# A change to a kernel

A Trainium2 kernel in raw Bass. Each change is traced through the code before it is run; then its result is given, and at the end why.

## The inputs

From the reference program:

~~~python
kernel_name = 'mk_gnn_preln_d2_gnn_r8_1e4cef'
~~~

The reference program's inputs, by name, type and shape:

~~~text
x: float32 [12500, 256]
src: int32 [212500]
dst: int32 [212500]
edge_type_16: int32 [212500]
edge_weight1: float32 [212500, 1]
L0_gnn_Wq: float32 [256, 256]
L0_gnn_bq: float32 [256]
L0_gnn_Wk: float32 [256, 256]
L0_gnn_bk: float32 [256]
L0_gnn_Wv: float32 [256, 256]
L0_gnn_bv: float32 [256]
L0_gnn_Wo: float32 [256, 256]
L0_gnn_bo: float32 [256]
L1_gnn_weight: float32 [16, 256, 256]
L1_gnn_gate_weight: float32 [16, 256, 1]
~~~

## The kernel

This version passes the check below. Parts that the changes do not touch are left out, as marked.

~~~python
import concourse.bass as bass
from concourse import mybir
from contextlib import ExitStack
F32 = mybir.dt.float32
F32R = mybir.dt.float32r
BF16 = mybir.dt.bfloat16
I32 = mybir.dt.int32
ALU = mybir.AluOpType
ACT = mybir.ActivationFunctionType
AX = mybir.AxisListType
P = 128
D = 256
C = D // P
H = 8
HD = D // H
R = 16
N = 12500
E = 212500
B = 14
PAIRS = B // 2
RING = 3
BLOCKS = -(-E // (P * B))
FULL = E // (P * B)
TAIL = E - FULL * P * B
TAIL_P, TAIL_B = TAIL // B, TAIL % B
TILES = -(-N // P)
# ... lines 27 to 31 left out
NEG = -3e38
# ... lines 33 to 55 left out
def build(nc, x, src, dst, etype, eweight, wq, bq, wk, bk, wv, bv, wo, bo, wrel, wgate, out):
# ... lines 57 to 64 left out
    run_flags = dram("run_flags", [BLOCKS, 2 * P], F32)
    max_rows = dram("max_rows", [N + P, H], F32)
    acc_rows = dram("acc_rows", [N + P, D], F32)
    with ExitStack() as whole:
        def keep(name, shape, dt):
            return whole.enter_context(nc.sbuf_tensor(name, shape, dt))
# ... lines 71 to 73 left out
        iota_col = keep("iota_col", [P, 1], F32)
        eps = keep("eps", [P, 1], F32)
        src_idx = keep("src_idx", [P, BLOCKS, B], I32)
        msg_idx = keep("msg_idx", [P, BLOCKS, B], I32)
        weight = keep("weight", [P, BLOCKS, B], F32)
        local = keep("local", [P, BLOCKS, B], F32)
        new_run = keep("new_run", [P, BLOCKS, B], F32)
        not_first = keep("not_first", [P, BLOCKS, B], F32)
        not_last = keep("not_last", [P, BLOCKS, B], F32)
        base = keep("base", [P, BLOCKS], I32)
        low_base = keep("low_base", [P, BLOCKS], I32)
        low_local = keep("low_local", [P, BLOCKS, B], F32)
        low_shift = keep("low_shift", [P, BLOCKS], F32)
        is_last = keep("is_last", [P, BLOCKS], F32)
        irregular = keep("irregular", [P, 1], I32)
        carry_row = keep("carry_row", [P, BLOCKS], F32)
# ... lines 90 to 94 left out
        attend_any(nc, any_sems, q_rows, kv_rows, agg_rows, max_rows, irregular, ident, iota_row, iota_col, src_idx, local, base)
        messages(nc, x, agg_rows, wo, bo, wrel, wgate, x1_rows, msg_rows, ident, eps)
        collect(nc, msg_rows, x1_rows, iota_row, msg_idx, weight, low_base, low_local, low_shift, out)
        collect_any(nc, any_sems, msg_rows, x1_rows, acc_rows, irregular, ident, iota_row, iota_col, msg_idx, weight, local,
                    base, out)
def project(nc, x, src, dst, etype, eweight, wq, bq, wk, bk, wv, bv, q_rows, kv_rows, run_flags, local_rows, ident,
            iota_row, iota_col, eps, src_idx, msg_idx, weight, local, new_run, not_first, not_last, base, low_base, low_local, low_shift,
            is_last, carry_row, irregular):
    with ExitStack() as ctx:
# ... lines 104 to 107 left out
        def sem(name):
            return ctx.enter_context(nc.semaphore(name))
        w_all = sb("w_all", [P, C, 3 * D])
        w_hi = sb("wp_hi", [P, C, 3 * D], F32R)
        w_lo = sb("wp_lo", [P, C, 3 * D], F32R)
# ... lines 113 to 123 left out
        h_hi = sb("hp_hi", [P, 2, C, P], F32R)
        h_lo = sb("hp_lo", [P, 2, C, P], F32R)
# ... lines 126 to 131 left out
        dst_i = sb("dst_i", [P, BLOCKS, B], I32)
        type_i = sb("type_i", [P, BLOCKS, B], I32)
        dst_f = sb("dst_f", [P, BLOCKS, B])
        lasts = sb("lasts", [P, BLOCKS])
        before = sb("before", [P, BLOCKS])
        flags = sb("flags", [P, BLOCKS, 2])
        sel = sb("sel", [P, 2, P])
        ends = sb("ends", [P, 2, BLOCKS])
        first_f = sb("first_f", [P, BLOCKS])
        low_first = sb("low_first", [P, BLOCKS])
        tmp = sb("tmp", [P, BLOCKS])
        tmp2 = sb("tmp2", [P, BLOCKS])
        zeros = sb("zeros", [P, 2 * D])
        all_ones = sb("all_ones", [P, P])
        steps = sb("steps", [P, BLOCKS, B])
        faults = sb("faults", [P, BLOCKS, B])
        fault = sb("fault", [P, 2])
        fault_max = sb("fault_max", [P, 1])
        hT_ps = [ps(f"hT_ps{i}", [P, C, P]) for i in range(2)]
        kv_ps = [ps(f"kv_ps{i}", [P, 2 * D]) for i in range(2)]
        q_ps = [ps(f"q_ps{i}", [P, D]) for i in range(2)]
        ends_ps = ps("ends_ps", [P, 2, BLOCKS])
        fault_ps = ps("fault_ps", [P, 2])
# ... lines 155 to 158 left out
        lists_in = sem("lists_in")
# ... lines 160 to 163 left out
        w_hi_got, w_lo_got = sem("wp_hi_got"), sem("wp_lo_got")
        q_put, mm_done, kv_got, q_got = sem("q_put"), sem("mm_done"), sem("kv_got"), sem("q_got")
        hi_got, lo_got = sem("hi_got"), sem("lo_got")
        rows_set, rows_in, first_got, rows_got, rows_out = (sem("rows_set"), sem("rows_in"), sem("first_row_got"),
# ... lines 168 to 173 stand in the diff
                                                                sem("flags_got"), sem("flags_out"))
        block = ctx.enter_context(nc.Block())
        @block.sync
        def _(sp):
            for c in range(C):
# ... lines 179 to 192 left out
            sp.dma_start(q_rows[N:N + P, :], zeros[:, :]).then_inc(zeros_out, 16)
# ... lines 194 to 198 left out
            for i in range(4, TILES):
# ... lines 200 to 206 left out
        def _(pool):
            pool.iota(iota_row[:, :], [[1, P]], base=0, channel_multiplier=0,
                      allow_small_or_imprecise_dtypes=True).then_inc(consts, 1)
            pool.iota(iota_col[:, :], [[0, 1]], base=0, channel_multiplier=1,
                      allow_small_or_imprecise_dtypes=True).then_inc(consts, 1)
            def store(j, u):
                i = 2 * j + u
                if isinstance(i, int) and i == TILES - 1:
                    pool.wait_ge(kv_out[1 - u], 16 * (TILES // 2))
                    pool.wait_ge(q_out[1 - u], 16 * (TILES // 2))
                wait(pool, kv_got, i + 1)
# ... lines 218 to 232 stand in the diff
            act.wait_ge(lists_set, 4)
            for tile, flat in ((dst_i, dst), (src_idx, src), (type_i, etype), (weight, eweight)):
                blocks = flat[0:FULL * P * B].rearrange("(s p b) -> p s b", p=P, b=B)
                act.dma_start(tile[:, 0:FULL, :], blocks).then_inc(lists_in, 16)
                tail = flat[FULL * P * B:FULL * P * B + TAIL_P * B].rearrange("(p b) -> p b", b=B)
                act.dma_start(tile[0:TAIL_P, FULL, :], tail).then_inc(lists_in, 16)
                if TAIL_B:
                    rest = flat[E - TAIL_B:E].rearrange("(p b) -> p b", p=1)
                    act.dma_start(tile[TAIL_P:TAIL_P + 1, FULL, 0:TAIL_B], rest).then_inc(lists_in, 16)
# ... lines 242 to 249 left out
            def high_part(i, u):
                act.wait_ge(hT_put, i + 1)
                wait(act, mm_done, i - 1)
                nc.scalar.copy(h_hi[:, u, :, :], hT_ps[u][:, :, :]).then_inc(h_hi_got, 1)
            act.wait_ge(weights_in, 16 * (3 * C + 3))
            for c in range(C):
                nc.scalar.copy(heads_apart(w_hi[:, c, 0:2 * D]), heads_inside(w_all[:, c, 0:2 * D])).then_inc(w_hi_got, 1)
                nc.scalar.copy(w_hi[:, c, 2 * D:3 * D], w_all[:, c, 2 * D:3 * D]).then_inc(w_hi_got, 1)
# ... lines 258 to 260 left out
            def body(j, u):
                i = 2 * j + u
                if not (isinstance(i, int) and i == TILES - 1):
                    high_part(i + 1, 1 - u)
                if not (isinstance(i, int) and i >= TILES - 2):
# ... lines 266 to 269 left out
                nc.scalar.copy(q2[:, u, 0:D], qf[:, u, :]).then_inc(hi_got, 1)
            rounds(act, body, TILES, 2)
        @block.tensor
        def _(pe):
            pe.wait_ge(consts, 4)
            def transposes(i, u):
                pe.wait_ge(h_got, i + 1)
                wait(pe, h_lo_got, i - 1)
                for c in range(C):
                    last = nc.tensor.transpose(hT_ps[u][:, c, :], ht[:, u, c * P:(c + 1) * P], ident[:, :])
                last.then_inc(hT_put, 1)
            def split_products(out, u, c, cols, start, stop):
                nc.tensor.matmul(out, h_hi[:, u, c, :], w_hi[:, c, cols], start=start, stop=False)
                nc.tensor.matmul(out, h_hi[:, u, c, :], w_lo[:, c, cols], start=False, stop=False)
# ... lines 284 to 291 stand in the diff
                split_products(q_ps[u][:, :], u, 0, slice(0, D), True, False)
# ... lines 293 to 308 stand in the diff
            nc.vector.memset(zeros[:, :], 0.0).then_inc(zeros_set, 1)
            nc.vector.memset(dst_rows[:, :], PAD_NODE).then_inc(rows_set, 1)
            nc.vector.memset(dst_i[:, :, :], PAD_NODE).then_inc(lists_set, 1)
            nc.vector.memset(src_idx[:, :, :], 0).then_inc(lists_set, 1)
            nc.vector.memset(type_i[:, :, :], 0).then_inc(lists_set, 1)
            nc.vector.memset(weight[:, :, :], 0.0).then_inc(lists_set, 1)
            dve.wait_ge(consts, 3)
            nc.vector.tensor_scalar(ident[:, :], iota_row[:, :], iota_col[:, 0:1], None,
                                    ALU.is_equal).then_inc(consts, 1)
            dve.wait_ge(weights_in, 16 * (3 * C + 3))
            nc.vector.tensor_scalar(heads_apart(b_q[:, :]), heads_inside(b_q_in[:, :]), HD ** -0.5, None, ALU.mult
# ... lines 320 to 328 left out
            def affine(i, u):
                dve.wait_ge(std_got, i + 1)
                wait(dve, h_got, i - 1)
                nc.vector.reciprocal(rstd[:, u:u + 1], std[:, u:u + 1]).then_inc(rstd_got, 1)
                dve.wait_ge(rstd_got, i + 1)
                nc.vector.scalar_tensor_tensor(shift[:, u:u + 1], mv[:, u, 0:1], -1.0, rstd[:, u:u + 1], ALU.mult,
                                               ALU.mult).then_inc(shift_got, 1)
            def low_part(i, u):
                dve.wait_ge(h_hi_got, i + 1)
                wait(dve, mm_done, i - 1)
                nc.vector.tensor_tensor(h_lo[:, u, :, :], hT_ps[u][:, :, :], h_hi[:, u, :, :].bitcast(F32),
                                        ALU.subtract).then_inc(h_lo_got, 1)
            dve.wait_ge(w_hi_got, 2 * C)
            for c in range(C):
                nc.vector.tensor_tensor(heads_apart(w_lo[:, c, 0:2 * D]), heads_inside(w_all[:, c, 0:2 * D]),
                                        heads_apart(w_hi[:, c, 0:2 * D].bitcast(F32)), ALU.subtract).then_inc(w_lo_got, 1)
                nc.vector.tensor_tensor(w_lo[:, c, 2 * D:3 * D], w_all[:, c, 2 * D:3 * D],
                                        w_hi[:, c, 2 * D:3 * D].bitcast(F32), ALU.subtract).then_inc(w_lo_got, 1)
            moments(0, 0, 0)
            affine(0, 0)
# ... lines 349 to 367 stand in the diff
                nc.vector.tensor_tensor(kv[:, u, :], kv_ps[u][:, :], b_kv[:, :], ALU.add).then_inc(kv_got, 1)
                dve.wait_ge(hi_got, i + 1)
                nc.vector.tensor_tensor(q2[:, u, D:2 * D], qf[:, u, :], q2[:, u, 0:D].bitcast(F32),
                                        ALU.subtract).then_inc(lo_got, 1)
                if i == 8:
                    dve.wait_ge(rows_in, 32)
                    nc.vector.tensor_scalar(first_row[:, :], dst_rows[:, 0:1], float(N), None, ALU.min
                                            ).then_inc(first_got, 1)
# ... lines 376 to 452 stand in the diff
        def sb(name, shape, dt=F32):
            return ctx.enter_context(nc.sbuf_tensor(name, shape, dt))
        def ps(name, shape, dt=F32):
            return ctx.enter_context(nc.psum_tensor(name, shape, dt))
        def sem(name):
            return ctx.enter_context(nc.semaphore(name))
# ... lines 459 to 509 left out
        def _(sp):
# ... lines 511 to 518 left out
            def loads(i):
# ... lines 520 to 530 left out
                sp.dma_start(list_flags[v][:, 0:2 * P],
                             run_flags[i:i + 1, :].broadcast_to([H, 2 * P])).then_inc(flags_in[v], 16)
# ... lines 533 to 554 left out
        def _(dve):
            nc.vector.memset(one[:, :], 1.0).then_inc(tables_set, 1)
            nc.vector.memset(starts[:, :], NEG).then_inc(tables_set, 1)
            for v in range(2):
                nc.vector.memset(list_flags[v][:, :], NEG).then_inc(tables_set, 1)
            nc.vector.memset(list_fwd[:, :, :], 0.0).then_inc(tables_set, 1)
            nc.vector.tensor_scalar(minus_row[:, :], iota_col[:, :], -1.0, None, ALU.mult).then_inc(tables_set, 1)
            dve.wait_ge(tables_set, TABLES)
            def product(i, g):
# ... lines 564 to 570 left out
                nc.vector.tensor_tensor(k, k, qe_ps[g % 2][:, 0:QG[g], :], ALU.mult).then_inc(prod_got, 1)
            def run_maxima(i):
                u = i % RING
                dve.wait_ge(prod_got, len(QG) * (i + 1))
                nc.vector.tensor_reduce(score[:, :, :], kv[u][:, :, 0:D].rearrange("p t (h d) -> p h t d", h=H), AX.X,
                                        ALU.add).then_inc(score_got, 1)
# ... lines 577 to 582 left out
                nc.vector.tensor_tensor_scan(run_max[:, ::-1], starts[:, 1:H * B + 1][:, ::-1], run_fwd[:, ::-1], 0.0,
                                             ALU.add, ALU.max).then_inc(run_got, 1)
            def borders(i):
# ... lines 586 to 588 left out
                ends = ends_max[:, :, :].rearrange("h p j -> h (p j)")
                nc.vector.tensor_tensor_scan(list_fwd[:, v, :], list_flags[v][:, 0:2 * P], ends,
                                             list_fwd[:, 1 - v, 2 * P - 1:2 * P], ALU.add, ALU.max).then_inc(lfwd_got, 1)
                lmax = list_max[:, :, :].rearrange("h p j -> h (p j)")
                dve.wait_ge(lfwd_got, i + 1)
                nc.vector.tensor_tensor_scan(lmax[:, ::-1], list_flags[v][:, 1:2 * P + 1][:, ::-1],
                                             list_fwd[:, v, ::-1], 0.0, ALU.add, ALU.max).then_inc(lmax_got, 1)
                dve.wait_ge(lmax_got, i + 1)
                nc.vector.tensor_scalar(drop[:, :], list_fwd[:, 1 - v, 2 * P - 1:2 * P],
                                        list_max[:, 0, 0:1], 0.0, ALU.subtract, ALU.min).then_inc(drop_got, 1)
            def exponents(i):
                wide = [P, H, B]
                dve.wait_ge(back_put, i + 1)
                nc.vector.tensor_tensor(seg_first[:, :, :], back_ps[:, 0, :].unsqueeze(2).broadcast_to(wide),
                                        not_first[:, i:i + 1, :].broadcast_to(wide), ALU.add).then_inc(segs_got, 1)
                nc.vector.tensor_tensor(seg_last[:, :, :], back_ps[:, 1, :].unsqueeze(2).broadcast_to(wide),
                                        not_last[:, i:i + 1, :].broadcast_to(wide), ALU.add).then_inc(segs_got, 1)
# ... lines 606 to 612 left out
                nc.vector.tensor_tensor(arg[:, :, :], score[:, :, :], seg_all[:, :, :],
                                        ALU.subtract).then_inc(arg_got, 1)
            def one_hots(i):
                wide = [P, B, P]
# ... lines 617 to 619 left out
            def weigh(i):
                u = i % RING
                dve.wait_ge(exp_got, i + 1)
                for part in HALVES:
# ... lines 624 to 626 left out
                    nc.vector.tensor_tensor(v, v, e, ALU.mult).then_inc(ev_got, 1)
            def carry(i):
# ... lines 629 to 632 left out
                nc.vector.tensor_tensor(
                    carried[:, :].rearrange("o (d h) -> o d h", h=H), carry_ps[:, :].rearrange("o (d h) -> o d h", h=H),
                    fade[:, :].unsqueeze(1).broadcast_to([1, AGG // H, H]), ALU.mult).then_inc(carried_got, 1)
# ... lines 636 to 655 left out
        def _(act):
# ... lines 657 to 666 left out
            def take_sums(i):
# ... lines 668 to 670 left out
                nc.scalar.copy(sums[u][:, :], sum_ps[:, :]).then_inc(sums_got, 1)
            def list_out(i):
                act.wait_ge(list_put, i + 1)
                nc.scalar.copy(ends_max[:, :, :].rearrange("h p j -> h j p"), list_ps).then_inc(list_got, 1)
# ... lines 675 to 679 left out
            def run_starts(i):
                nc.scalar.copy(starts[:, 0:H * B].rearrange("p (h t) -> p h t", h=H),
                               new_run[:, i:i + 1, :].broadcast_to([P, H, B])).then_inc(starts_got, 1)
# ... lines 683 to 700 left out
        def _(pe):
# ... lines 702 to 727 left out
            def take_carry(i):
                pe.wait_ge(sums_got, i + 1)
                nc.tensor.matmul(carry_ps[:, :], is_last[:, i:i + 1], sums[i % RING][:, :], start=True,
# ... lines 731 to 763 left out
def messages(nc, x, agg_rows, wo, bo, wrel, wgate, x1_rows, msg_rows, ident, eps):
    with ExitStack() as ctx:
        def sb(name, shape, dt=F32):
            return ctx.enter_context(nc.sbuf_tensor(name, shape, dt))
        def ps(name, shape, dt=F32):
# ... lines 769 to 774 stand in the diff
        w_lo = sb("w_lo", [P, C, R, D], F32R)
        gate_w = sb("gate_w", [P, C, R])
        gate_hi = sb("gate_hi", [P, C, R], F32R)
        gate_lo = sb("gate_lo", [P, C, R], F32R)
# ... lines 779 to 783 left out
        attT = sb("attT", [P, C, P])
# ... lines 785 to 791 left out
        h_hi = sb("h_hi", [P, 2, C, P], F32R)
        h_lo = sb("h_lo", [P, 2, C, P], F32R)
        gate = sb("gate", [P, 2, R])
        msg = sb("msg", [P, 2, R, D])
        big_ps = [ps(f"big_ps{i}", [P, 2, D]) for i in range(4)]
        attT_ps = ps("attT_ps", [P, C, P])
        hT_ps = ps("hiddenT_ps", [P, C, P])
# ... lines 799 to 805 stand in the diff
                                                      sem("x1_got"))
        attT_put, attT_got, o_put = sem("attT_put"), sem("attT_got"), sem("o_put")
        stats_got, mv_got, std_got, rstd_got, shift_got = (sem("stats_got1"), sem("mv_got1"), sem("std_got1"),
# ... lines 809 to 815 left out
        G = R // 2
        msg_view = msg_rows.rearrange("(n r) d -> n r d", r=R)
        def at(i, n):
            return isinstance(i, int) and i == n
        @block.gpsimd
        def _(pool):
# ... lines 822 to 827 left out
                pool.nop(nofuse=True)
                pool.dma_start(agg[:, u, :], agg_rows[bass.ds(row0(i), P), :]).then_inc(agg_in[u], 16)
                pool.dma_start(xt[:, u, :], x[bass.ds(row0(i), P), :]).then_inc(agg_in[u], 16)
# ... lines 831 to 839 stand in the diff
                    sp.wait_ge(x1_out[1 - u], 16 * (TILES // 2))
                    sp.wait_ge(msg_out[1 - u], 32 * (TILES // 2))
                sp.wait_ge(x1_got, i + 1)
                sp.nop(nofuse=True)
                sp.dma_start(x1_rows[bass.ds(row0(i), P), :], x1[:, u, :]).then_inc(x1_out[u], 16)
                for half in range(2):
                    rels = slice(half * R // 2, (half + 1) * R // 2)
# ... lines 847 to 849 left out
                    sp.dma_start(msg_view[bass.ds(row0(i), P), rels, :], msg[:, u, rels, :]).then_inc(msg_out[u], 16)
            rounds(sp, store, TILES, 2)
            for u in range(2):
                sp.wait_ge(x1_out[u], 16 * (TILES // 2))
                sp.wait_ge(msg_out[u], 32 * (TILES // 2))
        @block.vector
        def _(dve):
            def attention(i, j, u):
# ... lines 858 to 863 left out
                nc.vector.tensor_tensor(
                    att[:, :].rearrange("p (d h) -> p d h", h=H), agg[:, u, 0:D].rearrange("p (d h) -> p d h", h=H),
                    inv[:, u, :].unsqueeze(1).broadcast_to([P, HD, H]), ALU.mult).then_inc(att_got, 1)
                wait(dve, x1_got, i)
                nc.vector.tensor_tensor(xb[:, :], xt[:, u, :], b_o[:, :], ALU.add).then_inc(xb_got, 1)
            def residual(i, j, u):
# ... lines 870 to 872 left out
                if not isinstance(j, int) or j > 0:
                    dve.wait_ge(x1_out[u], 16 * j)
                nc.vector.tensor_tensor(x1[:, u, :], o_ps[:, :], xb[:, :], ALU.add).then_inc(x1_got, 1)
# ... lines 876 to 880 left out
            def affine(i):
                dve.wait_ge(std_got, i + 1)
                wait(dve, h_got, i)
                nc.vector.reciprocal(rstd[:, :], std[:, :]).then_inc(rstd_got, 1)
                dve.wait_ge(rstd_got, i + 1)
                nc.vector.scalar_tensor_tensor(shift[:, :], mv[:, 0:1], -1.0, rstd[:, :], ALU.mult,
                                               ALU.mult).then_inc(shift_got, 1)
            def low_part(i, u):
                dve.wait_ge(hi_got, i + 1)
                wait(dve, big_put, G * (i - 1))
                nc.vector.tensor_tensor(h_lo[:, u, :, :], hT_ps[:, :, :], h_hi[:, u, :, :].bitcast(F32),
                                        ALU.subtract).then_inc(lo_got, 1)
            def scaled(i, u, g):
                wait(dve, big_put, G * i + g + 1)
                for rel in (2 * g, 2 * g + 1):
                    last = nc.vector.tensor_scalar(msg[:, u, rel, :], big_ps[g % 4][:, rel % 2, :],
                                                   gate[:, u, rel:rel + 1], None, ALU.mult)
                last.then_inc(odd_got, 1)
            def body(j, u):
                i = 2 * j + u
                more = not at(i, TILES - 1)
# ... lines 902 to 905 left out
                if not isinstance(j, int) or j > 0:
# ... lines 907 to 911 left out
                if more:
                    affine(i1)
                scaled(i, u, 5)
# ... lines 915 to 933 stand in the diff
            def attention_turned(i):
                act.wait_ge(attT_put, i + 1)
                wait(act, o_put, i)
                nc.scalar.copy(attT[:, :, :], attT_ps[:, :, :]).then_inc(attT_got, 1)
# ... lines 938 to 944 left out
            def high_part(i, u):
                act.wait_ge(hT_put, i + 1)
                wait(act, big_put, G * (i - 1))
                nc.scalar.copy(h_hi[:, u, :, :], hT_ps[:, :, :]).then_inc(hi_got, 1)
# ... lines 949 to 952 left out
            def scaled(i, u, g):
                wait(act, big_put, G * i + g + 1)
                for rel in (2 * g, 2 * g + 1):
                    last = nc.scalar.activation(msg[:, u, rel, :], big_ps[g % 4][:, rel % 2, :], ACT.Copy,
                                                scale=gate[:, u, rel:rel + 1])
                last.then_inc(even_got, 1)
            def body(j, u):
                i = 2 * j + u
                more = not at(i, TILES - 1)
                i1, u1 = i + 1, 1 - u
                act.wait_ge(gate_got, i + 1)
                if not isinstance(j, int) or j > 0:
# ... lines 965 to 971 left out
                scaled(i, u, 4)
                if more:
                    high_part(i1, u1)
# ... lines 975 to 990 stand in the diff
            def attention_turned(i):
                pe.wait_ge(att_got, i + 1)
                wait(pe, attT_got, i)
                for c in range(C):
                    last = nc.tensor.transpose(attT_ps[:, c, :], att[:, c * P:(c + 1) * P], ident[:, :])
                last.then_inc(attT_put, 1)
            def output(i):
                pe.wait_ge(attT_got, i + 1)
                wait(pe, x1_got, i)
                for c in range(C):
                    last = nc.tensor.matmul(o_ps[:, :], attT[:, c, :], w_o[:, c, :], start=c == 0, stop=c == C - 1)
                last.then_inc(o_put, 1)
            def hidden_turned(i):
                pe.wait_ge(h_got, i + 1)
                wait(pe, lo_got, i)
                for c in range(C):
                    last = nc.tensor.transpose(hT_ps[:, c, :], ht[:, c * P:(c + 1) * P], ident[:, :])
                last.then_inc(hT_put, 1)
            def split_products(out, u, hi, lo):
                n = 0
                for c in range(C):
                    for h, w in ((h_hi, hi), (h_hi, lo), (h_lo, hi)):
                        last = nc.tensor.matmul(out, h[:, u, c, :], w(c), start=n == 0, stop=n == 3 * C - 1)
# ... lines 1014 to 1019 left out
                               lambda c: gate_lo[:, c, :]).then_inc(gate_put, 1)
            def body(j, u):
                i = 2 * j + u
# ... lines 1023 to 1028 stand in the diff
                        continue
                    if g == 1:
                        attention_turned(i1)
                    elif g == 2:
                        output(i1)
                    elif g == 5:
                        hidden_turned(i1)
                    elif g == 6:
                        gates(i1, u1)
            pe.wait_ge(weights_in, 48)
# ... lines 1039 to 1045 stand in the diff
    with ExitStack() as ctx:
        def sb(name, shape, dt=F32):
            return ctx.enter_context(nc.sbuf_tensor(name, shape, dt))
        def sem(name):
            return ctx.enter_context(nc.semaphore(name))
        msg = [sb(f"msg_in{u}", [P, B, D]) for u in range(RING)]
# ... lines 1052 to 1064 left out
        def _(sp):
            def store(i, j, u):
                wait(sp, result_got, i + 1)
                sp.nop(nofuse=True)
                if not isinstance(i, int) or i > 0:
# ... lines 1070 to 1072 left out
                first = sp.value_load(low_base[0:1, bass.ds(i, 1)], min_val=0, max_val=N - P)
                sp.dma_start(out[bass.ds(first, P), :], result[u][:, :]).then_inc(out_done[u], 16)
            def body(j, u):
# ... lines 1076 to 1078 left out
                first = sp.value_load(low_base[0:1, bass.ds(i, 1)], min_val=0, max_val=N - P)
                sp.dma_start(x1[u][:, :], x1_rows[bass.ds(first, P), :]).then_inc(x1_in[u], 16)
                if not isinstance(i, int) or i >= RING:
# ... lines 1082 to 1088 left out
        def _(pool):
            def body(j, u):
# ... lines 1091 to 1093 left out
                for t in range(B):
                    pool.indirect_dma_start(
                        out=msg[u][:, t, :], out_offset=None, in_=msg_rows,
# ... lines 1097 to 1100 left out
        def _(dve):
            local_flat = low_local[:, :, :].rearrange("p s b -> p (s b)")
            weight_flat = weight[:, :, :].rearrange("p s b -> p (s b)")
            def finish(i, j, u):
# ... lines 1105 to 1108 left out
                nc.vector.scalar_tensor_tensor(result[u][:, :], sums[u][:, :], 0.0, x1[u][:, :], ALU.max,
                                               ALU.add).then_inc(result_got, 1)
            def body(j, u):
# ... lines 1112 to 1118 left out
                if not (isinstance(i, int) and i == 0):
                    ip, up, jp = step(j, u, -1)
                    nc.vector.tensor_scalar(onward[u][:, :], iota_row[:, :], low_shift[:, bass.ds(i, 1)], None,
                                            ALU.is_equal).then_inc(onward_got, 1)
# ... lines 1123 to 1126 left out
        def _(act):
            def body(j, u):
# ... lines 1129 to 1131 left out
                nc.scalar.copy(sums[u][:, :], sum_ps[u][:, :]).then_inc(sums_got, 1)
# ... lines 1133 to 1160 left out
def group_setup(nc, g, local, base, iota_row, iota_col, ready):
    nc.vector.tensor_tensor(g["dst_all"].rearrange("p (s b) -> p s b", b=B), local[:, :, :],
                            base[:, :].unsqueeze(2).broadcast_to([P, BLOCKS, B]), ALU.add).then_inc(ready, 1)
    nc.vector.memset(g["ones"][:, :], 1.0).then_inc(ready, 1)
    nc.vector.tensor_scalar(g["before"][:, :], iota_row[:, :], iota_col[:, 0:1], None, ALU.is_lt).then_inc(ready, 1)
    nc.vector.tensor_scalar(g["spare"][:, :], iota_col[:, 0:1], float(N), None, ALU.add).then_inc(ready, 1)
def group_column(nc, dve, k, g, grouped, written, put, put_before, puts, idx, ident, spread_ps):
# ... lines 1168 to 1175 left out
    nc.vector.tensor_scalar(g["real"][:, :], g["node"][:, :], float(N), None, ALU.is_lt).then_inc(grouped, 1)
# ... lines 1177 to 1183 left out
    nc.vector.tensor_reduce(g["dup"][:, :], g["earlier"][:, :], AX.X, ALU.max).then_inc(grouped, 1)
# ... lines 1185 to 1188 left out
    nc.vector.scalar_tensor_tensor(g["offset"][:, :], g["node"][:, :], g["spare"][:, 0:1], g["leads"][:, :],
                                   ALU.subtract, ALU.mult).then_inc(grouped, 1)
    dve.wait_ge(grouped, GROUP_STEPS * k + 9)
    nc.vector.tensor_tensor(g["slot"][:, :], g["offset"][:, :], g["spare"][:, :], ALU.add).then_inc(grouped, 1)
# ... lines 1193 to 1198 left out
def fill(eng, rows, width, tile, done, fills):
    whole = (N + P) // P
    before = 16 * (whole + 1) * fills
# ... lines 1202 to 1206 left out
def attend_any(nc, sems, q_rows, kv_rows, agg_rows, max_rows, irregular, ident, iota_row, iota_col, src_idx, local, base):
    with ExitStack() as ctx:
        def sb(name, shape, dt=F32):
            return ctx.enter_context(nc.sbuf_tensor(name, shape, dt))
        def sem(name):
            return sems[name]
# ... lines 1213 to 1268 left out
        def _(dve):
            with dve.If(dve.value_load(irregular[0:1, 0:1], min_val=0, max_val=1) > 0):
# ... lines 1271 to 1274 left out
                wide = [P, H, P]
# ... lines 1276 to 1350 left out
def collect_any(nc, sems, msg_rows, x1_rows, acc_rows, irregular, ident, iota_row, iota_col, msg_idx, weight, local, base,
                out):
    with ExitStack() as ctx:
        def sb(name, shape, dt=F32):
            return ctx.enter_context(nc.sbuf_tensor(name, shape, dt))
        def sem(name):
            return sems[name]
        g = group_tiles(sb, "_c")
        msg = sb("msg_c", [P, D])
# ... lines 1360 to 1459 left out
~~~

## The check

Each version is built for the chip and then run in the instruction-level simulator with its race detector on. The run must end, and the outputs must be finite and agree with the reference within bounds. A version can fail by a data race, a semaphore race, a deadlock, NaN or inf, wrong values, a read of memory that it has not written, or a refusal by the build. The simulator fills memory that was never written with NaN and refuses most reads of bytes that still belong to an earlier tile.

## Change 1, to the kernel above

~~~diff
--- before.py
+++ after.py
@@ -168,6 +168,7 @@
                                                             sem("local_row_got"), sem("rows_out"))
         kv_out = [sem(f"kv_out{i}") for i in range(2)]
         q_out = [sem(f"q_out{i}") for i in range(2)]
+        LISTS = 20
         laid, fault_got = sem("laid"), sem("fault_got")
         zeros_set, zeros_out = sem("zeros_set"), sem("zeros_out")
         ends_put, lasts_got, before_in, flags_got, flags_out = (sem("ends_put"), sem("lasts_got"), sem("before_in"),
@@ -218,15 +219,17 @@
                 pool.dma_start(kv_rows[bass.ds(row0(i), P), :], kv[:, u, :]).then_inc(kv_out[u], 16)
                 wait(pool, lo_got, i + 1)
                 pool.dma_start(q_rows[row0(i):row0(i) + P, :], q2[:, u, :].bitcast(F32)).then_inc(q_out[u], 16)
+                if i == LISTS + 2:
+                    pool.wait_ge(lasts_got, 1)
+                    pool.dma_start(before[1:P, :], lasts[0:P - 1, :]).then_inc(before_in, 16)
+                    pool.dma_start(before[0:1, 1:BLOCKS], lasts[P - 1:P, 0:BLOCKS - 1]).then_inc(before_in, 16)
+                if i == LISTS + 30:
+                    pool.wait_ge(flags_got, 1)
+                    pool.dma_start(run_flags.rearrange("s (p j) -> p s j", j=2), flags[:, :, :]).then_inc(flags_out, 16)
             rounds(pool, store, TILES, 2)
             for u in range(2):
                 pool.wait_ge(kv_out[u], 16 * (TILES // 2))
                 pool.wait_ge(q_out[u], 16 * (TILES // 2))
-            pool.wait_ge(lasts_got, 1)
-            pool.dma_start(before[1:P, :], lasts[0:P - 1, :]).then_inc(before_in, 16)
-            pool.dma_start(before[0:1, 1:BLOCKS], lasts[P - 1:P, 0:BLOCKS - 1]).then_inc(before_in, 16)
-            pool.wait_ge(flags_got, 1)
-            pool.dma_start(run_flags.rearrange("s (p j) -> p s j", j=2), flags[:, :, :]).then_inc(flags_out, 16)
             pool.wait_ge(flags_out, 16)
         @block.scalar
         def _(act):
@@ -284,8 +287,11 @@
                 return nc.tensor.matmul(out, h_lo[:, u, c, :], w_hi[:, c, cols], start=False, stop=stop)
             def body(j, u):
                 i = 2 * j + u
-                if isinstance(i, int) and i == 0:
+                if i == 0:
                     transposes(0, 0)
+                if i < TILES - 1:
+                    transposes(i + 1, 1 - u)
+                if i == 0:
                     pe.wait_ge(w_lo_got, 2 * C)
                 pe.wait_ge(h_lo_got, i + 1)
                 wait(pe, q_got, i - 1)
@@ -293,16 +299,17 @@
                 split_products(q_ps[u][:, :], u, 1, slice(0, D), False, True).then_inc(q_put, 1)
                 wait(pe, kv_got, i - 1)
                 split_products(kv_ps[u][:, :], u, 0, slice(D, 3 * D), True, False)
-                if not (isinstance(i, int) and i == TILES - 1):
-                    transposes(i + 1, 1 - u)
                 split_products(kv_ps[u][:, :], u, 1, slice(D, 3 * D), False, True).then_inc(mm_done, 1)
+                if i == LISTS + 2:
+                    pe.wait_ge(laid, 3)
+                    nc.tensor.matmul(ends_ps[:, 0, :], sel[:, 0, :], dst_f[:, :, 0], start=True, stop=True)
+                    nc.tensor.matmul(ends_ps[:, 1, :], sel[:, 1, :], dst_f[:, :, B - 1], start=True,
+                                     stop=True).then_inc(ends_put, 1)
+                if i == LISTS + 44:
+                    pe.wait_ge(fault_got, 2)
+                    nc.tensor.matmul(fault_ps[:, :], all_ones[:, :], fault[:, :], start=True,
+                                     stop=True).then_inc(ends_put, 1)
             rounds(pe, body, TILES, 2)
-            pe.wait_ge(laid, 3)
-            nc.tensor.matmul(ends_ps[:, 0, :], sel[:, 0, :], dst_f[:, :, 0], start=True, stop=True)
-            nc.tensor.matmul(ends_ps[:, 1, :], sel[:, 1, :], dst_f[:, :, B - 1], start=True,
-                             stop=True).then_inc(ends_put, 1)
-            pe.wait_ge(fault_got, 2)
-            nc.tensor.matmul(fault_ps[:, :], all_ones[:, :], fault[:, :], start=True, stop=True).then_inc(ends_put, 1)
         @block.vector
         def _(dve):
             nc.vector.memset(eps[:, :], EPS).then_inc(consts, 1)
@@ -349,19 +356,113 @@
             moments(1, 0, 1)
             low_part(0, 0)
             affine(1, 1)
+            done = [0]
+            def then(ins):
+                done[0] += 1
+                ins.then_inc(laid, 1)
+            def laid_all():
+                dve.wait_ge(laid, done[0])
+            first = dst_f[:, :, 0:1].broadcast_to([P, BLOCKS, B])
+            final = dst_f[:, :, B - 1:B].broadcast_to([P, BLOCKS, B])
+            wide = [P, BLOCKS, B]
+            def lists(n):
+                if n == 0:
+                    dve.wait_ge(lists_in, 16 * 4 * (3 if TAIL_B else 2))
+                    then(nc.vector.tensor_copy(dst_f[:, :, :], dst_i[:, :, :]))
+                    then(nc.vector.tensor_scalar(sel[:, 0, :], iota_col[:, 0:1].broadcast_to([P, P]), 0.0, None,
+                                                 ALU.is_equal))
+                    then(nc.vector.tensor_scalar(sel[:, 1, :], iota_col[:, 0:1].broadcast_to([P, P]), float(P - 1), None,
+                                                 ALU.is_equal))
+                elif n == 1:
+                    laid_all()
+                    nc.vector.memset(before[0:1, 0:1], -1.0)
+                    nc.vector.tensor_copy(lasts[:, :], dst_f[:, :, B - 1]).then_inc(lasts_got, 1)
+                elif n == 2:
+                    then(nc.vector.scalar_tensor_tensor(msg_idx[:, :, :], src_idx[:, :, :], float(R), type_i[:, :, :],
+                                                        ALU.mult, ALU.add))
+                elif n == 3:
+                    then(nc.vector.tensor_tensor(new_run[:, :, 1:B], dst_f[:, :, 1:B], dst_f[:, :, 0:B - 1],
+                                                 ALU.not_equal))
+                    then(nc.vector.memset(new_run[:, :, 0:1], 1.0))
+                elif n == 4:
+                    then(nc.vector.tensor_tensor(not_first[:, :, :], dst_f[:, :, :], first, ALU.not_equal))
+                elif n == 5:
+                    then(nc.vector.tensor_tensor(not_last[:, :, :], dst_f[:, :, :], final, ALU.not_equal))
+                elif n == 6:
+                    dve.wait_ge(ends_put, 1)
+                    then(nc.vector.tensor_copy(ends[:, :, :], ends_ps[:, :, :]))
+                    laid_all()
+                    then(nc.vector.tensor_scalar(first_f[:, :], ends[:, 0, :], float(N), None, ALU.min))
+                    then(nc.vector.tensor_scalar(low_first[:, :], ends[:, 0, :], float(N - P), None, ALU.min))
+                elif n in (7, 8, 9):
+                    mask = (new_run, not_first, not_last)[n - 7]
+                    then(nc.vector.tensor_scalar(mask[:, :, :], mask[:, :, :], NEG, None, ALU.mult))
+                elif n == 10:
+                    laid_all()
+                    then(nc.vector.tensor_copy(base[:, :], first_f[:, :]))
+                    then(nc.vector.tensor_copy(low_base[:, :], low_first[:, :]))
+                    then(nc.vector.tensor_tensor(tmp[:, :], ends[:, 1, :], first_f[:, :], ALU.subtract))
+                elif n == 11:
+                    then(nc.vector.tensor_tensor(local[:, :, :], dst_f[:, :, :],
+                                                 first_f[:, :].unsqueeze(2).broadcast_to(wide), ALU.subtract))
+                elif n == 12:
+                    then(nc.vector.tensor_tensor(carry_row[:, 1:BLOCKS], ends[:, 1, 0:BLOCKS - 1], first_f[:, 1:BLOCKS],
+                                                 ALU.subtract))
+                    then(nc.vector.memset(carry_row[:, 0:1], -1.0))
+                    then(nc.vector.tensor_tensor(tmp2[:, 1:BLOCKS], low_first[:, 0:BLOCKS - 1], low_first[:, 1:BLOCKS],
+                                                 ALU.subtract))
+                    then(nc.vector.memset(tmp2[:, 0:1], 0.0))
+                elif n == 13:
+                    laid_all()
+                    then(nc.vector.tensor_scalar(is_last[:, :], tmp[:, :], iota_col[:, 0:1], None, ALU.is_equal))
+                    then(nc.vector.tensor_scalar(low_shift[:, :], tmp2[:, :], iota_col[:, 0:1], None, ALU.add))
+                    dve.wait_ge(before_in, 32)
+                    then(nc.vector.tensor_tensor(flags[:, :, 0], before[:, :], dst_f[:, :, 0], ALU.not_equal))
+                    then(nc.vector.tensor_tensor(flags[:, :, 1], dst_f[:, :, 0], dst_f[:, :, B - 1], ALU.not_equal))
+                elif n == 14:
+                    laid_all()
+                    nc.vector.tensor_scalar(flags[:, :, :], flags[:, :, :], NEG, None, ALU.mult).then_inc(flags_got, 1)
+                elif n == 15:
+                    then(nc.vector.tensor_scalar(dst_f[:, :, :], dst_f[:, :, :], float(N), None, ALU.min))
+                    then(nc.vector.tensor_scalar(before[:, :], before[:, :], float(N), None, ALU.min))
+                    then(nc.vector.memset(all_ones[:, :], 1.0))
+                elif n == 16:
+                    laid_all()
+                    then(nc.vector.tensor_tensor(steps[:, :, 1:B], dst_f[:, :, 1:B], dst_f[:, :, 0:B - 1],
+                                                 ALU.subtract))
+                elif n == 17:
+                    then(nc.vector.tensor_tensor(steps[:, :, 0], dst_f[:, :, 0], before[:, :], ALU.subtract))
+                    then(nc.vector.scalar_tensor_tensor(tmp[:, :], dst_f[:, :, B - 1], float(N - 1), first_f[:, :],
+                                                        ALU.min, ALU.subtract))
+                elif n == 18:
+                    laid_all()
+                    then(nc.vector.scalar_tensor_tensor(faults[:, :, :], steps[:, :, :], 1.0, steps[:, :, :], ALU.subtract,
+                                                        ALU.mult))
+                elif n == 19:
+                    then(nc.vector.tensor_scalar(tmp2[:, :], tmp[:, :], float(P - 1), None, ALU.is_gt))
+                    laid_all()
+                    nc.vector.tensor_reduce(fault[:, 1:2], tmp2[:, :], AX.X, ALU.max).then_inc(fault_got, 1)
+                elif n == 20:
+                    nc.vector.tensor_reduce(fault[:, 0:1], faults[:, :, :], AX.XY, ALU.max).then_inc(fault_got, 1)
+                elif n == 24:
+                    dve.wait_ge(ends_put, 2)
+                    nc.vector.tensor_reduce(fault_max[:, :], fault_ps[:, :], AX.X, ALU.max).then_inc(fault_got, 1)
+                elif n == 25:
+                    dve.wait_ge(fault_got, 3)
+                    nc.vector.tensor_scalar(irregular[:, :], fault_max[:, :], 0.5, None, ALU.is_gt)
             def body(j, u):
                 i = 2 * j + u
                 two_more = not (isinstance(i, int) and i >= TILES - 2)
                 if two_more:
                     moments(i + 2, j + 1, u)
+                if i < TILES - 1:
+                    low_part(i + 1, 1 - u)
+                if two_more:
+                    affine(i + 2, u)
                 dve.wait_ge(q_put, i + 1)
                 wait(dve, lo_got, i - 1)
                 nc.vector.scalar_tensor_tensor(qf[:, u, :], q_ps[u][:, :], HD ** -0.5, b_q[:, :], ALU.mult,
                                                ALU.add).then_inc(q_got, 1)
-                if two_more:
-                    affine(i + 2, u)
-                if not (isinstance(i, int) and i == TILES - 1):
-                    low_part(i + 1, 1 - u)
                 dve.wait_ge(mm_done, i + 1)
                 if not isinstance(j, int) or j > 0:
                     dve.wait_ge(kv_out[u], 16 * j)
@@ -376,77 +477,9 @@
                     dve.wait_ge(first_got, 1)
                     nc.vector.tensor_scalar(local_row[:, :], dst_rows[:, :], first_row[:, 0:1], None, ALU.subtract
                                             ).then_inc(rows_got, 1)
+                if i >= LISTS and i % 2 == 0:
+                    lists((i - LISTS) // 2)
             rounds(dve, body, TILES, 2)
-            done = [0]
-            def then(ins):
-                done[0] += 1
-                ins.then_inc(laid, 1)
-            dve.wait_ge(lists_in, 16 * 4 * (3 if TAIL_B else 2))
-            then(nc.vector.tensor_copy(dst_f[:, :, :], dst_i[:, :, :]))
-            then(nc.vector.tensor_scalar(sel[:, 0, :], iota_col[:, 0:1].broadcast_to([P, P]), 0.0, None,
-                                         ALU.is_equal))
-            then(nc.vector.tensor_scalar(sel[:, 1, :], iota_col[:, 0:1].broadcast_to([P, P]), float(P - 1), None,
-                                         ALU.is_equal))
-            dve.wait_ge(laid, done[0])
-            nc.vector.memset(before[0:1, 0:1], -1.0)
-            nc.vector.tensor_copy(lasts[:, :], dst_f[:, :, B - 1]).then_inc(lasts_got, 1)
-            then(nc.vector.scalar_tensor_tensor(msg_idx[:, :, :], src_idx[:, :, :], float(R), type_i[:, :, :],
-                                                ALU.mult, ALU.add))
-            first = dst_f[:, :, 0:1].broadcast_to([P, BLOCKS, B])
-            final = dst_f[:, :, B - 1:B].broadcast_to([P, BLOCKS, B])
-            then(nc.vector.tensor_tensor(new_run[:, :, 1:B], dst_f[:, :, 1:B], dst_f[:, :, 0:B - 1], ALU.not_equal))
-            then(nc.vector.memset(new_run[:, :, 0:1], 1.0))
-            then(nc.vector.tensor_tensor(not_first[:, :, :], dst_f[:, :, :], first, ALU.not_equal))
-            then(nc.vector.tensor_tensor(not_last[:, :, :], dst_f[:, :, :], final, ALU.not_equal))
-            dve.wait_ge(ends_put, 1)
-            then(nc.vector.tensor_copy(ends[:, :, :], ends_ps[:, :, :]))
-            dve.wait_ge(laid, done[0])
-            for mask in (new_run, not_first, not_last):
-                then(nc.vector.tensor_scalar(mask[:, :, :], mask[:, :, :], NEG, None, ALU.mult))
-            then(nc.vector.tensor_scalar(first_f[:, :], ends[:, 0, :], float(N), None, ALU.min))
-            then(nc.vector.tensor_scalar(low_first[:, :], ends[:, 0, :], float(N - P), None, ALU.min))
-            dve.wait_ge(laid, done[0])
-            then(nc.vector.tensor_copy(base[:, :], first_f[:, :]))
-            then(nc.vector.tensor_copy(low_base[:, :], low_first[:, :]))
-            wide = [P, BLOCKS, B]
-            then(nc.vector.tensor_tensor(local[:, :, :], dst_f[:, :, :], first_f[:, :].unsqueeze(2).broadcast_to(wide),
-                                         ALU.subtract))
-            then(nc.vector.tensor_tensor(low_local[:, :, :], dst_f[:, :, :],
-                                         low_first[:, :].unsqueeze(2).broadcast_to(wide), ALU.subtract))
-            then(nc.vector.tensor_tensor(tmp[:, :], ends[:, 1, :], first_f[:, :], ALU.subtract))
-            then(nc.vector.tensor_tensor(carry_row[:, 1:BLOCKS], ends[:, 1, 0:BLOCKS - 1], first_f[:, 1:BLOCKS],
-                                         ALU.subtract))
-            then(nc.vector.memset(carry_row[:, 0:1], -1.0))
-            then(nc.vector.tensor_tensor(tmp2[:, 1:BLOCKS], low_first[:, 0:BLOCKS - 1], low_first[:, 1:BLOCKS],
-                                         ALU.subtract))
-            then(nc.vector.memset(tmp2[:, 0:1], 0.0))
-            dve.wait_ge(laid, done[0])
-            then(nc.vector.tensor_scalar(is_last[:, :], tmp[:, :], iota_col[:, 0:1], None, ALU.is_equal))
-            then(nc.vector.tensor_scalar(low_shift[:, :], tmp2[:, :], iota_col[:, 0:1], None, ALU.add))
-            dve.wait_ge(before_in, 32)
-            then(nc.vector.tensor_tensor(flags[:, :, 0], before[:, :], dst_f[:, :, 0], ALU.not_equal))
-            then(nc.vector.tensor_tensor(flags[:, :, 1], dst_f[:, :, 0], dst_f[:, :, B - 1], ALU.not_equal))
-            dve.wait_ge(laid, done[0])
-            nc.vector.tensor_scalar(flags[:, :, :], flags[:, :, :], NEG, None, ALU.mult).then_inc(flags_got, 1)
-            then(nc.vector.tensor_scalar(dst_f[:, :, :], dst_f[:, :, :], float(N), None, ALU.min))
-            then(nc.vector.tensor_scalar(before[:, :], before[:, :], float(N), None, ALU.min))
-            then(nc.vector.memset(all_ones[:, :], 1.0))
-            dve.wait_ge(laid, done[0])
-            then(nc.vector.tensor_tensor(steps[:, :, 1:B], dst_f[:, :, 1:B], dst_f[:, :, 0:B - 1], ALU.subtract))
-            then(nc.vector.tensor_tensor(steps[:, :, 0], dst_f[:, :, 0], before[:, :], ALU.subtract))
-            then(nc.vector.scalar_tensor_tensor(tmp[:, :], dst_f[:, :, B - 1], float(N - 1), first_f[:, :],
-                                                ALU.min, ALU.subtract))
-            dve.wait_ge(laid, done[0])
-            then(nc.vector.scalar_tensor_tensor(faults[:, :, :], steps[:, :, :], 1.0, steps[:, :, :], ALU.subtract,
-                                                ALU.mult))
-            then(nc.vector.tensor_scalar(tmp2[:, :], tmp[:, :], float(P - 1), None, ALU.is_gt))
-            dve.wait_ge(laid, done[0])
-            nc.vector.tensor_reduce(fault[:, 0:1], faults[:, :, :], AX.XY, ALU.max).then_inc(fault_got, 1)
-            nc.vector.tensor_reduce(fault[:, 1:2], tmp2[:, :], AX.X, ALU.max).then_inc(fault_got, 1)
-            dve.wait_ge(ends_put, 2)
-            nc.vector.tensor_reduce(fault_max[:, :], fault_ps[:, :], AX.X, ALU.max).then_inc(fault_got, 1)
-            dve.wait_ge(fault_got, 3)
-            nc.vector.tensor_scalar(irregular[:, :], fault_max[:, :], 0.5, None, ALU.is_gt)
 def attend(nc, q_rows, kv_rows, run_flags, local_rows, agg_rows, ident, iota_row, iota_col, src_idx, local, new_run,
            not_first, not_last, base, is_last, carry_row):
     with ExitStack() as ctx:
@@ -769,6 +802,8 @@
             return ctx.enter_context(nc.psum_tensor(name, shape, dt))
         def sem(name):
             return ctx.enter_context(nc.semaphore(name))
+        PARTS = 4
+        part_rels = [slice(part * R // PARTS, (part + 1) * R // PARTS) for part in range(PARTS)]
         w_o = sb("w_o", [P, C, D])
         b_o = sb("b_o", [P, D])
         w_hi = sb("w_hi", [P, C, R, D], F32R)
@@ -799,7 +834,7 @@
         o_ps = ps("o_ps", [P, D])
         gate_ps = ps("gate_ps", [P, R])
         weights_in = sem("weights_in1")
-        rel_in = [sem(f"rel_in{c}") for c in range(C)]
+        rel_in = [sem(f"rel_in{part}") for part in range(PARTS)]
         w_hi_got, w_lo_got = sem("w_hi_got"), sem("w_lo_got")
         agg_in = [sem(f"agg_in{u}") for u in range(2)]
         inv0_got, inv_got, att_got, xb_got, x1_got = (sem("inv0_got"), sem("inv_got"), sem("att_got"), sem("xb_got"),
@@ -831,9 +866,11 @@
             rounds(pool, load, TILES, 2)
         @block.sync
         def _(sp):
-            for c in range(C):
-                sp.dma_start(msg[:, c, :, :],
-                             wrel[:, c * P:(c + 1) * P, :].rearrange("r p d -> p r d")).then_inc(rel_in[c], 16)
+            for part in range(PARTS):
+                for c in range(C):
+                    sp.dma_start(msg[:, c, part_rels[part], :],
+                                 wrel[part_rels[part], c * P:(c + 1) * P, :].rearrange("r p d -> p r d")
+                                 ).then_inc(rel_in[part], 16)
             def store(j, u):
                 i = 2 * j + u
                 if at(i, TILES - 1):
@@ -915,19 +952,24 @@
                 if more:
                     low_part(i1, u1)
                 scaled(i, u, 7)
+            def weights_low(part):
+                rels = part_rels[part]
+                dve.wait_ge(w_hi_got, part + 2)
+                nc.vector.tensor_tensor(w_lo[:, :, rels, :], msg[:, :, rels, :], w_hi[:, :, rels, :].bitcast(F32),
+                                        ALU.subtract).then_inc(w_lo_got, 1)
             dve.wait_ge(weights_in, 48)
             attention(0, 0, 0)
-            for c in range(C):
-                dve.wait_ge(w_hi_got, c + 1)
-                nc.vector.tensor_tensor(w_lo[:, c, :, :], msg[:, c, :, :], w_hi[:, c, :, :].bitcast(F32),
-                                        ALU.subtract).then_inc(w_lo_got, 1)
-            dve.wait_ge(w_hi_got, C + 1)
+            dve.wait_ge(w_hi_got, 1)
             nc.vector.tensor_tensor(gate_lo[:, :, :], gate_w[:, :, :], gate_hi[:, :, :].bitcast(F32),
                                     ALU.subtract).then_inc(w_lo_got, 1)
-            dve.wait_ge(w_lo_got, C + 1)
             residual(0, 0, 0)
+            weights_low(0)
             affine(0)
+            weights_low(1)
             low_part(0, 0)
+            weights_low(2)
+            weights_low(3)
+            dve.wait_ge(w_lo_got, PARTS + 1)
             rounds(dve, body, TILES, 2)
         @block.scalar
         def _(act):
@@ -975,16 +1017,21 @@
                 scaled(i, u, 6)
                 if more:
                     gates(i1, u1)
-            for c in range(C):
-                act.wait_ge(rel_in[c], 16)
-                nc.scalar.copy(w_hi[:, c, :, :], msg[:, c, :, :]).then_inc(w_hi_got, 1)
+            def weights_high(part):
+                rels = part_rels[part]
+                act.wait_ge(rel_in[part], 16 * C)
+                nc.scalar.copy(w_hi[:, :, rels, :], msg[:, :, rels, :]).then_inc(w_hi_got, 1)
             act.wait_ge(weights_in, 48)
             nc.scalar.copy(gate_hi[:, :, :], gate_w[:, :, :]).then_inc(w_hi_got, 1)
             attention_turned(0)
+            weights_high(0)
+            weights_high(1)
             hidden(0, 0)
             high_part(0, 0)
+            weights_high(2)
+            weights_high(3)
             gates(0, 0)
-            act.wait_ge(w_lo_got, C + 1)
+            act.wait_ge(w_lo_got, PARTS + 1)
             rounds(act, body, TILES, 2)
         @block.tensor
         def _(pe):
@@ -1023,6 +1070,8 @@
                 i1, u1 = i + 1, 1 - u
                 for g in range(G):
                     wait(pe, odd_got if g % 2 else even_got, G // 2 * i + g // 2 - 1)
+                    if at(i, 0) and g % 2 == 0:
+                        pe.wait_ge(w_lo_got, g // 2 + 2)
                     split_products(big_ps[g % 4][:, :, :], u, lambda c: w_hi[:, c, 2 * g:2 * g + 2, :],
                                    lambda c: w_lo[:, c, 2 * g:2 * g + 2, :]).then_inc(big_put, 1)
                     if at(i, TILES - 1):
@@ -1039,7 +1088,7 @@
             attention_turned(0)
             output(0)
             hidden_turned(0)
-            pe.wait_ge(w_lo_got, C + 1)
+            pe.wait_ge(w_lo_got, 1)
             gates(0, 0)
             rounds(pe, body, TILES, 2)
 def collect(nc, msg_rows, x1_rows, iota_row, msg_idx, weight, low_base, low_local, low_shift, out):
~~~

### Trace

1. Hunks in order.
 - `project` gains `LISTS = 20`.
 - Pool: the `before` and `run_flags` DMAs move into `store` at i = 22 and i = 50.
 - PE: `transposes(i + 1)` moves ahead of the q products. The `ends_ps` and `fault_ps` matmuls move to i = 22 and i = 64.
 - DVE: the list code becomes `lists(n)`, n = 0..25, called on even i from 20. `low_part(i + 1)` and `affine(i + 2)` move ahead of the q read. The old straight-line block is removed.
 - `messages`: `PARTS = 4`, four `rel_in` semaphores, staging of `wrel` in `msg` by relation quarter, and `w_hi`, `w_lo`, `gate_hi`, `gate_lo` in a new order with new `w_hi_got` and `w_lo_got` counts. PE waits by quarter in tile 0.

2. Is `i` a Python integer in `project`? TILES = ceil(12500/128) = 98. The definition of `rounds` is left out, but the kept `if i == 8:` does work needed exactly once, and the kept `q_rows[row0(i):row0(i) + P, :]` slices by plain ends. The printed lines therefore indicate unrolled integers here. DVE calls `lists` at i = 20, 22, ..., 96, so n runs 0..38. Every branch up to n = 25 (i = 70) is reached.

3. Does the moved transpose deadlock? In PE body 0, `transposes(0, 0)` runs, then `transposes(1, 1)` waits for h_got 2 and no positive h_lo_got count. The DVE prelude does `low_part(0, 0)` and then `affine(1, 1)`; the first needs only `high_part(0)`, which follows transposes(0). The ACT prelude lines are left out, but these demands form no cycle. DVE body 0 then runs moments(2) and low_part(1). The latter waits for h_hi_got 2, supplied by ACT `high_part(1)` after hT_put 2, which PE now gives first. affine(2) precedes the q wait, and PE needs only h_lo_got 1 for q(0).
 Middle trip i = 40: PE's transposes(41) waits h_lo_got 40, so `hT_ps[1]` of tile 39 has been read by the subtraction, which itself followed the ACT copy through `h_hi_got`. low_part(41) waits mm_done 40, so tile 39's products from `h_lo[:, 1]` are finished. At i = 97 both moves are skipped by `i < TILES - 1`. No cycle appears.

4. Do the list handshakes cross?
 - n = 0 (i = 20) gives laid 3. PE at i = 22 waits laid 3 and gives ends_put 1. DVE needs that at n = 6 (i = 32).
 - n = 1 (i = 22) gives lasts_got. Pool waits for it in store 22, and DVE needs before_in 32 at n = 13 (i = 46).
 - n = 14 (i = 48) gives flags_got, which Pool takes at i = 50.
 - n = 19 and n = 20 (i = 58, 60) give fault_got 1 and 2. PE takes 2 at i = 64, and DVE needs ends_put 2 at n = 24 (i = 68).
 - n = 25 (i = 70) waits fault_got 3.
 Each producer sits in an earlier trip than the consumer's need, so the counts close.

5. Are same-engine reads on DVE covered? The Trainium skill says that the pipeline drain does not make a Vector read-after-write safe, so waits matter. The run masks of n = 3..5 are covered by `laid_all()` in n = 6, before the multiplications at n = 7..9. `first_f` and `low_first` come after that wait but are covered by n = 10's. `tmp` and `tmp2` are covered at n = 13. `flags` is covered at n = 14, the clipped `dst_f` at n = 16, `steps` at n = 18. `faults` and `tmp2` are covered by the wait inside n = 19, before both reductions. These close.

6. Which outputs of the removed block are still written? Compared name by name, `before` apart:
 - `dst_f`, `sel`, `lasts`, `msg_idx`, `new_run`, `not_first`, `not_last`: n = 0..5.
 - `ends`, `first_f`, `low_first`: n = 6.
 - `base`, `low_base`, `tmp`: n = 10.
 - `local`: n = 11. `carry_row`, `tmp2`: n = 12.
 - `is_last`, `low_shift`, `flags`: n = 13 and 14. Fault tiles: n = 15..25.
 The removed block also held `then(nc.vector.tensor_tensor(low_local[:, :, :], dst_f[:, :, :], low_first...`. In the new code n = 11 contains only the `local[:, :, :]` subtraction, and n = 12 goes on to `carry_row`. No added line names `low_local`.

7. Is `low_local` still read? It is allocated by `keep("low_local", [P, BLOCKS, B], F32)` and handed to `collect`, which forms `local_flat = low_local[:, :, :].rearrange("p s b -> p (s b)")` beside `weight_flat`. The lines that consume `local_flat` are left out, but the view exists to place each edge's message within its 128-row window from `low_base`. No printed line, and no added one, fills the tile any more. A left-out second writer is improbable, since the removed statement already wrote the whole tile. The tile is a fresh allocation of the outer stack, so its bytes were never written and hold NaN.
 What follows from the read? As a comparison scalar, NaN would match no column and could leave finite zero sums. As an arithmetic operand it would carry NaN on. Either way the first fault is the read of unwritten memory.

8. Remaining hunk: `messages` counts. ACT raises w_hi_got 1 with the gate, then 2..5 with the quarters; `weights_low(part)` waits part + 2. DVE's w_lo_got is 1 for the gate and 2..5 for the quarters. PE at tile 0 waits 2, 3, 4, 5 at g = 0, 2, 4, 6. Quarter 0 holds relations 0..3, which are g = 0 and 1, so the counts agree if `rounds` gives a literal first trip. `msg` is overwritten by `scaled` only after ACT and DVE both wait for PARTS + 1 = 5. Each `rel_in[part]` receives two DMAs, 32 = 16 * C, and the full value is awaited.
 Prelude chain: DVE residual(0) needs output(0), which needs ACT attention_turned(0), placed before the quarters. affine(0) needs ACT hidden(0), after quarters 0 and 1, which wait only on DMA. low_part(0) needs high_part(0), ahead of quarters 2 and 3. No cycle appears.

9. Forecast. The reordering and handshakes hold on the printed lines. The certain fault is the lost write of `low_local`, met when `collect` reads it on every schedule. The most likely report is a read of never-written memory; finite wrong sums or a NaN on the way are the weaker alternatives.

Verdict before the run: it reads memory that it has not written, or goes out of bounds (chance of passing: 4 in 100).

### Result

The version read memory that it had not written, or went out of bounds.

~~~text
RuntimeError: Attempt to read data for sbuf tensor low_local (id: 19) accessed memory that's uninitialized
~~~

## Trying a fix

Steps 6 and 7 found this fault. The message's `low_local` (id: 19) is the tile whose only printed writer stood in the removed block; `lists(11)` kept `local` alone. The repair restores that subtraction there, after `low_first` is covered in n = 10 and before n = 15 clips `dst_f`.

~~~diff
--- before.py
+++ after.py
@@ -406,4 +406,6 @@
                     then(nc.vector.tensor_tensor(local[:, :, :], dst_f[:, :, :],
                                                  first_f[:, :].unsqueeze(2).broadcast_to(wide), ALU.subtract))
+                    then(nc.vector.tensor_tensor(low_local[:, :, :], dst_f[:, :, :],
+                                                 low_first[:, :].unsqueeze(2).broadcast_to(wide), ALU.subtract))
                 elif n == 12:
                     then(nc.vector.tensor_tensor(carry_row[:, 1:BLOCKS], ends[:, 1, 0:BLOCKS - 1], first_f[:, 1:BLOCKS],
~~~

The new statement fills all of `low_local` before `collect` reads it. Its extra `laid` increment enters `done[0]`, so later `laid_all()` waits include it, and PE's wait for 3 is already past. No space is added. The remaining risk is a second fault in the reordered `messages` prelude, if it ran only after the stop or was never reached; the printed counts there agree, so passing is likely. Chance of passing: 90 in 100.

The patched version passed the check.

The run confirms that the restored write closes the reported read, with all of change 1 kept; the patched version was not run on a chip. It cures the fault: the values are computed, and no wait was added. Nothing is given up. The head of n = 12 would also do. The forecast's doubt over a `messages` prelude after the stop is weak: `build` prints `messages` before `collect`.

## Why change 1 failed

The deciding rule comes from the check: bytes of an SBUF tile that no instruction has written may not be read by a Vector instruction. A `keep` allocation and the view `local_flat` write nothing. Before the change, the full-tile subtraction in `project` protected the reader, which is likely the Vector work of `collect`, since that instruction is left out.

A chip would be harmed too, not run there: by the code nothing computes these window positions, so `collect` would work from whatever bytes the tile held.

The trace in hindsight. The forecast before change 1 was right. Step 6 decided it by matching outputs of the removed block against the new branches, and step 7 followed the tile to `collect`. Two slips, without effect: step 3 says "PE needs only h_lo_got 1 for q(0)", but PE's body 0 also has `pe.wait_ge(w_lo_got, 2 * C)`, count 4, which the DVE prelude supplies. Step 4 says "Each producer sits in an earlier trip than the consumer's need", but `lasts_got` is given by DVE at n = 1 in trip 22 and awaited by Pool in store 22, the same trip; the patched version keeps both lines, and the wait closes. Step 2 infers unrolled trips and step 7 infers no second writer from left-out lines; the message bears out the second for the bytes read. Step 8's link from `affine(0)` to `hidden(0)` also rests on left-out lines. The pass of the patched version shows that the list handshakes and the quarter counts hold in the simulator.

To carry over. When a straight-line block is split into numbered pieces spread over loop trips, list every tile the removed block wrote and find its writer in the new pieces, above all for tiles that a later stage reads.
